# A change to a kernel

A Trainium2 kernel in raw Bass. Each change is traced through the code before it is run; then its result is given, and at the end why.

## The inputs

From the reference program:

~~~python
kernel_name = 'mk_metaformer_d4_conv_nchw256_r4_406051'
~~~

The reference program's inputs, by name, type and shape:

~~~text
x: float32 [8, 64, 16, 16]
L0_conv_Wq: float32 [64, 64]
L0_conv_bq: float32 [64]
L0_conv_Wk: float32 [64, 64]
L0_conv_bk: float32 [64]
L0_conv_Wv: float32 [128, 64]
L0_conv_bv: float32 [128]
L0_conv_Wf: float32 [64, 64]
L0_conv_bf: float32 [64]
L0_conv_bn_gamma: float32 [64]
L0_conv_bn_beta: float32 [64]
L0_conv_bn_mean: float32 [64]
L0_conv_bn_var: float32 [64]
L0_ffn_router_w: float32 [8, 64]
L0_ffn_w1: float32 [8, 64, 64]
L0_ffn_b1: float32 [8, 64]
L0_ffn_w2: float32 [8, 64, 64]
L0_ffn_b2: float32 [8, 64]
L1_conv_qkv_w: float32 [192, 64]
L1_conv_qkv_b: float32 [192]
L1_conv_fc_w: float32 [4, 4]
L1_conv_fc_b: float32 [4]
L1_conv_ln_g: float32 [16]
L1_conv_ln_b: float32 [16]
L1_conv_proj_w: float32 [64, 64]
L1_conv_proj_b: float32 [64]
L1_ffn_gate_w: float32 [64, 16]
L1_ffn_gate_b: float32 [16]
L1_ffn_w1: float32 [16, 64, 128]
L1_ffn_w2: float32 [16, 64, 128]
L1_ffn_w3: float32 [16, 128, 64]
L2_conv_phi_w: float32 [24, 256]
L2_conv_phi_b: float32 [24]
L2_conv_rms_w: float32 [256]
L2_conv_alpha_pre: float32 [1]
L2_conv_alpha_post: float32 [1]
L2_conv_alpha_res: float32 [1]
L2_conv_conv_w: float32 [64, 64, 3, 3]
L2_conv_conv_b: float32 [64]
L2_ffn_router_w: float32 [8, 64]
L2_ffn_w1: float32 [8, 64, 64]
L2_ffn_b1: float32 [8, 64]
L2_ffn_w2: float32 [8, 64, 64]
L2_ffn_b2: float32 [8, 64]
L3_conv_codebook: float32 [256, 64]
L3_ffn_gate_w: float32 [64, 8]
L3_ffn_gate_b: float32 [8]
L3_ffn_W1: float32 [8, 64, 128]
L3_ffn_b1: float32 [8, 128]
L3_ffn_W2: float32 [8, 128, 64]
L3_ffn_b2: float32 [8, 64]
~~~

## The kernel

This version passes the check below. Parts that the changes do not touch are left out, as marked.

~~~python
import concourse.bass as bass
from concourse import mybir
from contextlib import ExitStack
B, C, H, W = 8, 64, 16, 16
P = 128
NT = B * H * W // P
HALF = NT // 2
NPIX = H * W
DILS = (1, 2, 4, 8)
PADX = 8
CODES = 256
EPS_C, EPS_T = 1e-6, 1e-5
MOE = [dict(E=8, D2=64, act="gelu", skip=True, norm=True, swiglu=False),
       dict(E=16, D2=128, act="silu", skip=False, norm=True, swiglu=True),
       dict(E=8, D2=64, act="gelu", skip=True, norm=True, swiglu=False),
# ... lines 16 to 22 stand in the diff
    "r": [("rw0", P, 8), ("rw1", P, 16), ("rw2", P, 8), ("rw3", P, 8), ("gb1", P, 16), ("gb3", P, 8),
          ("b1_0", P, 4), ("b1_2", P, 4), ("b1_3", P, 8), ("b2_0", 16, 64), ("b2_2", 16, 64), ("b2_3", 16, 64),
          ("rank8", P, 8), ("rank16", P, 16)],
    "l1": [("qkvw", P, 192), ("qkvb", P, 192), ("shift", P, 8 * P), ("fcrep", P, 4), ("fcb", P, 64), ("fcmask", P, 64),
           ("lng", P, 1), ("lnb", P, P), ("projw", P, 64), ("projb", P, 64)],
    "l2": [("samebatch", P, P), ("phi", 64, 96), ("rms", 64, 4), ("phib", P, 24), ("alpha", P, 24),
           ("convw", P, 576), ("convb", P, 64), ("cbT", P, CODES), ("first64", P, 1)],
    "w2": [("w2_0", P, 256), ("w2_2", P, 256)],
    "m0": [("w1_0", P, 512)],
    "m1": [("w1_1", P, 2048), ("wu_1", P, 2048), ("w2_1", P, 1024)],
    "m2": [("w1_2", P, 512)],
    "m3": [("w1_3", P, 1024), ("w2_3", P, 512)],
}
STAGED = ("m0", "m1", "m2", "m3")
WSCALE = 64.0
# ... lines 38 to 51 stand in the diff
def pack_columns(spec):
    at, where = 0, {}
    for name, rows, cols in spec:
        where[name] = (at, rows, cols)
        at += cols
    return where, at
def metaformer(nc: bass.Bass, dram, codebook, out):
    fp32, fp16, i32, u32 = mybir.dt.float32, mybir.dt.float16, mybir.dt.int32, mybir.dt.uint32
    ALU = mybir.AluOpType
    ACT = mybir.ActivationFunctionType
    AX = mybir.AxisListType.X
    ctx = ExitStack()
    with ctx:
        def sb(name, shape, dt=fp32):
            return ctx.enter_context(nc.sbuf_tensor(name, shape, dt))
        def sem(name):
            return ctx.enter_context(nc.semaphore(name))
        packs, K = {}, {}
        kvx_mem = sb("kvx_mem", [P, 3 * (NT + 2 * PADX) * 2 * C])
# ... lines 71 to 76 stand in the diff
            else:
                packs[pk] = sb("pack_" + pk, [P, width])[:, :]
            for name, (at, rows, cols) in where.items():
                K[name] = packs[pk][0:rows, at:at + cols]
        where, width = pack_columns(HALF_PACK)
        packs["half"] = sb("pack_half", [P, width], fp16)[:, :]
        for name, (at, rows, cols) in where.items():
            K[name] = packs["half"][0:rows, at:at + cols]
        at, _, cols = where["sel0"]
        K["sel0_rows"] = packs["half"][0:P, at:at + cols]
        WH, WL = {}, {}
        for _, name in SPLIT + [("", "mix"), ("", "projs")]:
# ... lines 89 to 91 left out
        res = sb("res", [P, NT, C])
        base = sb("base", [P, NT, C])
        xn = sb("xn", [P, NT, C])
        xt = sb("xt", [P, NT, 2, C], fp16)
        xs = sb("xs", [P, NT * P], fp16)
# ... lines 97 to 99 left out
        veps = sb("veps", [P, 64])
        rstd = sb("rstd", [P, 64])
        seed = sb("seed", [P, 64], i32)
        step_part = sb("step_part", [P, 64])
# ... lines 104 to 109 stand in the diff
        kvs = sb("kvs", [P, 64])
        gsum = sb("gsum", [P, 4])
        lg_mem = sb("lg_mem", [P, NT * 72])
        bdc = lg_mem[:, 0:512].rearrange("p (j b c) -> p j b c", j=4, b=16)
        bdg = lg_mem[:, 512:1024].rearrange("p (j b c) -> p j b c", j=4, b=16)
        eg = big[:, 2048:3072].rearrange("p (j n) -> p j n", j=4)
        qkg = big[:, 3072:4096].rearrange("p (j n) -> p j n", j=4)
# ... lines 117 to 120 left out
        q1 = sb("q1", [P, NT, C])
        kvx = kvx_mem[:, :].rearrange("p (r x a c) -> p r x a c", r=3, a=2, c=C)
# ... lines 123 to 126 left out
        lm = sb("lm", [P, P])
        ls = sb("ls", [P, P])
        stk = q1
        mix = sb("mix", [64 * 2, 64])
# ... lines 131 to 136 stand in the diff
        zrow = sb("zrow", [1, 512], fp16)
        xsum = sb("xsum", [P, 64])
        pooled = sb("pooled", [P, 64])
        pooledT = sb("pooledT", [64, P])
# ... lines 141 to 147 left out
        cb2 = big[:, 1024:1024 + CODES]
# ... lines 149 to 154 left out
        zq = kvx_mem[:, NT * CODES:NT * (CODES + C)].rearrange("p (t c) -> p t c", c=C)
# ... lines 156 to 162 left out
        cT = sb("cT", [P, NT * P], fp16)
# ... lines 164 to 171 left out
        acc_out = big[:, 0:512].rearrange("p (a n) -> p a n", a=2)
        b2low = sb("b2low", [16, 65])
        b2both = sb("b2both", [16, 64], fp16)
        bank = [ctx.enter_context(nc.psum_tensor(f"bank{i}", [P, 512], fp32)) for i in range(8)]
# ... lines 176 to 182 stand in the diff
            "logit_product logit_summed value_product tap_row_summed kv1_out kv1_in shift_out shift_in att_sub att_exp mix_set mix_out pb_out pbias_in "
            "cent_ready fsq_ready proj_out "
            "pads_set stack_T stack_act xsum_ready pool_out phis_ready poolT_in co_out cz_ready "
# ... lines 186 to 192 stand in the diff
        def spreads(m):
            return chunks * sum(units[a] for a in SPREAD if a < m)
        def added_before(m):
            return chunks * sum(units[a] for a in DIRECT if a < m)
        def low_on_pool(m, k):
            return MOE[m]["swiglu"] or k % 2 == 1
        def lows(m, k, pool):
# ... lines 200 to 205 stand in the diff
        slots = [big[:, 768 * n:768 * n + 768] for n in range(6)] + \
                [pool_prod[:, 768 * n:768 * n + 768] for n in range(3)]
        logit_slots = [slots[4 + n % 4] for n in range(4)] + slots[0:4] + [slots[4 + n % 4] for n in range(4)]
        def taps(r, i, a, c0, c1):
            first = kvx[:, r, PADX - DILS[i]:PADX - DILS[i] + NT, a, c0:c1]
            (part, parts), (tile, tiles), (one, cols) = first.ap
            return bass.AP(first.tensor, first.offset,
# ... lines 213 to 219 stand in the diff
                t = slice(4 * c, 4 * c + 4)
                sp.dma_start(out[:, t, :], res[:, t, :]).then_inc(S["stored"], 16)
            sp.wait_ge(S["stored"], 16 * chunks)
        @block.gpsimd
        def _(pool):
            def scale_weights(names):
                for name in names:
                    pool.wait_ge(loaded[PACK_OF[name]], 16)
                    if name not in POOL_SCALED:
                        pool.wait_ge(S["weight_high"], HIGHS.index(name) + 1)
                    nc.gpsimd.tensor_scalar(K[name], K[name], WSCALE, 1.0, ALU.mult, ALU.mult)\
                        .then_inc(S["weight_scaled"], 1)
            def weight_lows(names):
                for name in names:
                    pool.wait_ge(S["weight_high"], HIGHS.index(name) + 1)
                    cols = K[name].shape[1]
                    pool.wait_ge(S["weight_scaled"], POOL_LOWS.index(name) + 1)
                    for at in range(0, cols, SPLIT_COLS):
                        part = slice(at, min(at + SPLIT_COLS, cols))
                        last = nc.gpsimd.tensor_tensor(WL[name][:, part], K[name][:, part], WH[name][:, part],
                                                       ALU.subtract)
                    last.then_inc(S["weight_low_pool"], 1)
            nc.gpsimd.memset(zrow[:, :], 0.0).then_inc(S["consts_set"], 1)
            nc.gpsimd.memset(probe[:, :], 0.0).then_inc(S["consts_set"], 1)
# ... lines 244 to 251 stand in the diff
                for k in range(chunks * units[m]):
                    if low_on_pool(m, k):
                        n = first_unit[m] + k
# ... lines 255 to 266 left out
            scale_weights(["convw", "cbT"])
            weight_lows(["convw", "cbT"])
# ... lines 269 to 275 left out
            nc.gpsimd.tensor_tensor(base[:, :, :], res[:, :, :],
                                    cbs[:, :].unsqueeze(1).broadcast_to([P, NT, C]), ALU.add)\
# ... lines 278 to 280 left out
            nc.gpsimd.tensor_tensor(base[:, :, :], base[:, :, :], fx[:, :, :], ALU.add).then_inc(S["conv_added"], 1)
# ... lines 282 to 289 left out
        def _(act):
            for pk in ("c0", "half", "c1", "m0", "l1", "m2", "w2"):
                act.dma_start(packs[pk], dram[pk]).then_inc(loaded[pk], 16)
            def high(name, c, src=xn):
                act.wait_ge(S["src_ready"], chunks * SPL.index(name) + c + 1)
                nc.scalar.activation(xt[:, 4 * c:4 * c + 4, 0, :], src[:, 4 * c:4 * c + 4, :], ACT.Copy)\
                    .then_inc(S["high_ready"], 1)
            def split(name, between=None):
                src = {"stk": stk, "fln": fx}.get(name, xn)
                for c in range(2 if name in AFTER_MOE else 0, chunks):
                    high(name, c, src)
                if between:
                    between()
                if name in TRN:
                    act.wait_ge(S["halves_T"], 2 * TRN.index(name) + 1)
                    nc.scalar.activation(xs[:, 0:1024], bank[6][:, :].bitcast(fp16), ACT.Copy)\
                        .then_inc(S["chan_act"], 1)
# ... lines 307 to 313 left out
            def load_table(function):
                act.wait_ge(S["consts_set"], 2)
                nc.scalar.activation(probe[:, 1:2], probe[:, 0:1], function)
            def moe(m):
                cfg = MOE[m]
                E = cfg["E"]
# ... lines 320 to 328 left out
                N = chunks * units[m]
                if m == 3:
                    for k in range(N):
# ... lines 332 to 335 left out
                        for dst, done in ((g, "act_out"), (gh, "unit_high")):
                            nc.scalar.activation(dst[:, n % DEPTH, :], bank[k % 4][:, :], ACT.Gelu,
                                                 bias=K["b1_3"][:, k % units[m]:k % units[m] + 1],
                                                 scale=1 / WSCALE).then_inc(S[done], 1)
                    return
                if m in SPREAD:
                    for k in range(N):
# ... lines 343 to 346 left out
                        nc.scalar.activation(g[:, n % DEPTH, :], bank[k % 4][:, :], ACT.Gelu,
                                             bias=K[f"b1_{m}"][:, k % units[m]:k % units[m] + 1],
                                             scale=1 / WSCALE).then_inc(S["act_out"], 1)
# ... lines 350 to 352 left out
                    high(f"ln{2 * m + 2}", 0)
                    high(f"ln{2 * m + 2}", 1)
                    return
                for k in range(N + LAG + 1):
                    n = first_unit[m] + k
                    if k == N - 5:
                        high(f"ln{2 * m + 2}", 0)
                    if k == N - 3:
                        high(f"ln{2 * m + 2}", 1)
                    if k < N:
# ... lines 363 to 365 left out
                        nc.scalar.activation(g[:, n % DEPTH, :], bank[k % 2][:, :], ACT.Silu, scale=1 / WSCALE)\
                            .then_inc(S["act_out"], 1)
                    if HIGH_LAG <= k < N + HIGH_LAG:
                        n -= HIGH_LAG
                        act.wait_ge(S["weighted"], n + 1)
                        nc.scalar.activation(gh[:, n % DEPTH, :], gw[:, n % DEPTH, :], ACT.Copy)\
                            .then_inc(S["unit_high"], 1)
            def weight_high(name):
                if name in POOL_SCALED:
                    act.wait_ge(S["weight_scaled"], POOL_SCALED.index(name) + 1)
                else:
                    act.wait_ge(loaded[PACK_OF[name]], 16)
                nc.scalar.activation(WH[name], K[name], ACT.Copy, scale=1.0 if name in POOL_SCALED else WSCALE)\
# ... lines 379 to 395 stand in the diff
                nc.scalar.activation(qC[:, 4 * j:4 * j + 4, :], bank[6 + j][:, :], ACT.Copy)\
                    .then_inc(S["q_chan"], 1)
            act.wait_ge(S["gmax_ready"], 1)
# ... lines 399 to 402 left out
            split("ln1")
            act.wait_ge(loaded["r"], 16)
            act.wait_ge(S["weight_low_pool"], len(POOL_SCALED))
# ... lines 406 to 408 left out
            split("ln2")
            for n, (i, r) in enumerate(SHIFTS):
                act.wait_ge(S["shift_out"], n + 1)
                for kv in range(2):
                    nc.scalar.activation(kvx[:, r, PADX:PADX + NT, kv, 16 * i:16 * i + 16],
                                         bank[4 + n % 4][:, :].rearrange("p (x a c) -> p x a c", a=2, c=16)[:, :, kv, :],
                                         ACT.Copy).then_inc(S["shift_in"], 1)
# ... lines 416 to 419 left out
            split("stk")
            for h in range(2):
                act.wait_ge(S["cent_ready"], h + 1)
                nc.scalar.activation(fq[:, 8 * h:8 * h + 8, :], fx[:, 8 * h:8 * h + 8, :], ACT.Square)\
                    .then_inc(S["fsq_ready"], 1)
            split("fln")
            split("ln3")
            moe(1)
            load_table(ACT.Exp)
            split("ln4")
            for x in range(NT):
# ... lines 431 to 435 left out
                nc.scalar.activation(stack[:, :, x, :], bank[2 + x % 4][:, 0:3 * P].rearrange("p (r t) -> p r t", r=3),
                                     ACT.Copy).then_inc(S["stack_act"], 1)
            act.wait_ge(S["post_ready"], 1)
            for h in range(2):
                act.wait_ge(S["conv_out"], h + 1)
                nc.scalar.activation(fx[:, 8 * h:8 * h + 8, :], bank[h][:, :].rearrange("p (x c) -> p x c", c=C),
                                     ACT.Copy, scale=sc[:, 5:6]).then_inc(S["conv_scaled"], 1)
# ... lines 443 to 459 left out
        def _(dve):
# ... lines 461 to 468 left out
            def row(ap, n):
                return ap.unsqueeze(1).broadcast_to([ap.shape[0], n] + list(ap.shape[1:]))
            def rsqrt(dst, src, n):
                bits = seed[:, 0:n]
                seq(V.tensor_scalar(bits, src.bitcast(i32), 1, None, ALU.arith_shift_right))
                seq(V.tensor_scalar(dst.bitcast(i32), bits, -1.0, float(0x5F1FFFF9), ALU.mult, ALU.add))
                tmp, part = bits.bitcast(fp32), step_part[:, 0:n]
                seq(V.scalar_tensor_tensor(tmp, dst, -0.703952253, dst, ALU.mult, ALU.mult))
                seq(V.tensor_tensor(tmp, tmp, src, ALU.mult))
                seq(V.scalar_tensor_tensor(dst, tmp, 1.68191391, dst, ALU.add, ALU.mult))
                V.scalar_tensor_tensor(tmp, dst, -1.0, dst, ALU.mult, ALU.mult)
                seq(V.tensor_scalar_mul(part, dst, 3.0 / 8))
                seq(V.tensor_tensor(tmp, tmp, src, ALU.mult))
                seq(V.scalar_tensor_tensor(tmp, tmp, 10.0 / 3, tmp, ALU.add, ALU.mult))
                seq(V.scalar_tensor_tensor(dst, tmp, 5.0, part, ALU.add, ALU.mult))
            def low(name, c, src=xn):
                t = slice(4 * c, 4 * c + 4)
                dve.wait_ge(S["high_ready"], chunks * SPL.index(name) + c + 1)
                V.tensor_tensor(xt[:, t, 1, :], src[:, t, :], xt[:, t, 0, :], ALU.subtract)\
                    .then_inc(S["low_ready"], 1)
            def split(name):
                src = {"stk": stk, "fln": fx}.get(name, xn)
                for c in range(2 if name in AFTER_MOE else 0, chunks):
                    low(name, c, src)
                if name in TRN:
                    dve.wait_ge(S["halves_T"], 2 * TRN.index(name) + 2)
                    V.tensor_copy(xs[:, 1024:2048], bank[7][:, :].bitcast(fp16)).then_inc(S["chan_vec"], 1)
            def stats(src, x0, x1, eps, signal=False):
                for x in range(x0, x1):
                    last = V.bn_stats(bst[:, x, :], src[:, x, :])
                    if x == x0 and signal:
                        last.then_inc(S["norm_begun"], 1)
                seq(last)
                st, t = bst[:, x0:x1, :], slice(x0, x1)
                V.tensor_tensor(mean[:, t], st[:, :, 1], st[:, :, 4], ALU.add)
                V.tensor_tensor(gap[:, t], st[:, :, 1], st[:, :, 4], ALU.subtract)
                seq(V.tensor_tensor(veps[:, t], st[:, :, 2], st[:, :, 5], ALU.add))
                V.tensor_scalar_mul(mean[:, t], mean[:, t], 0.5)
                V.scalar_tensor_tensor(gap[:, t], gap[:, t], 0.25, gap[:, t], ALU.mult, ALU.mult)
                seq(V.tensor_scalar(veps[:, t], veps[:, t], 1.0 / C, eps, ALU.mult, ALU.add))
                seq(V.tensor_tensor(veps[:, t], veps[:, t], gap[:, t], ALU.add))
# ... lines 510 to 514 left out
            def early_norm(step):
# ... lines 516 to 553 left out
                else:
                    x = slice(4 * (step - 22), 4 * (step - 22) + 4)
                    V.tensor_tensor(xn[:, x, :], xn[:, x, :], bc(rstd[:, x], C), ALU.mult).then_inc(S["src_ready"], 1)
# ... lines 557 to 564 left out
            def ln(s, src, eps):
                x0 = 8 if f"ln{s}" in AFTER_MOE else 0
                stats(src, x0, NT, eps, signal=True)
                rsqrt(rstd[:, x0:NT], veps[:, x0:NT], NT - x0)
                normed(src, x0, NT)
                dve.wait_ge(S["src_ready"], chunks * SPL.index(f"ln{s}") + chunks)
                if s == 6:
                    code_distance(0)
                split(f"ln{s}")
# ... lines 574 to 577 left out
            def routing(m):
                cfg = MOE[m]
                E = cfg["E"]
# ... lines 581 to 657 left out
                V.tensor_copy(cT[0:2 * E, 1024:2048], bank[5][0:2 * E, :].bitcast(fp16)).then_inc(S["comb_vec"], 1)
            def moe(m):
                cfg = MOE[m]
                routing(m)
                U = units[m]
                N = chunks * U
# ... lines 664 to 670 left out
            def turned_units(m):
                U, N = units[m], chunks * units[m]
# ... lines 673 to 722 left out
                dve.wait_ge(S["src_ready"], chunks * SPL.index(f"ln{2 * m + 2}") + 2)
# ... lines 724 to 727 left out
            def add_output(m, j):
                U = units[m]
# ... lines 730 to 738 left out
            def gated_units(m):
                U, N, n0 = units[m], chunks * units[m], first_unit[m]
                for k in range(N + LAG + 1):
                    if k < N:
                        dve.wait_ge(S["act_out"], n0 + k + 1)
# ... lines 744 to 756 left out
                    if k == LAG + 2 * U + 24:
                        dve.wait_ge(S["src_ready"], chunks * SPL.index(f"ln{2 * m + 2}") + 2)
                        low(f"ln{2 * m + 2}", 0)
                    if k == LAG + 2 * U + 26:
                        low(f"ln{2 * m + 2}", 1)
                dve.wait_ge(S["out_added"], added_before(m) + N)
            def plain_units(m):
                N, n0 = chunks * units[m], first_unit[m]
                for k in range(N + PLAIN_LAG):
                    if k < N and not low_on_pool(m, k):
                        n = n0 + k
# ... lines 768 to 772 left out
            def mix_weights():
                dve.wait_ge(loaded["l1"], 16)
                seq(V.tensor_tensor(mix[:, :].rearrange("p (t c) -> p t c", c=16),
                                    K["fcmask"].rearrange("p (t c) -> p t c", c=16), bc(K["fcrep"], 16), ALU.mult))
                for h in range(2):
                    q = slice(64 * h, 64 * h + 64)
                    last = V.tensor_tensor(mix[q, :], mix[q, :], K["ident"][q, 64 * h:64 * h + 64], ALU.add)
                seq(last)
            def projection_weights():
                seq(V.tensor_scalar_mul(projs[:, :], K["projw"], K["lng"]))
                for name, a in (("mix", mix[:, :]), ("projs", projs[:, :])):
                    seq(V.tensor_scalar_mul(WH[name], a, WSCALE))
                    V.scalar_tensor_tensor(WL[name], a, WSCALE, WH[name], ALU.mult, ALU.subtract)\
                        .then_inc(S["mix_set"], 1)
            def last_bias():
                V.tensor_scalar_mul(b2both[:, :], K["b2_3"], WSCALE)
                V.tensor_scalar_add(b2low[:, 64:65], K["headmask"][0:16, 0:1], -1.0)
                seq(V.tensor_scalar_mul(b2low[:, 0:64], K["b2_3"], WSCALE))
                V.scalar_tensor_tensor(b2both[:, :], b2both[:, :], b2low[:, 64:65], b2low[:, 0:64], ALU.mult, ALU.add)\
                    .then_inc(S["b2_both"], 1)
            def phi_sums():
                dve.wait_ge(loaded["l2"], 16)
                seq(V.tensor_tensor(phig[:, :, :], K["phi"].rearrange("p (k n) -> p k n", n=4), row(K["rms"], 24),
# ... lines 796 to 802 stand in the diff
                    V.scalar_tensor_tensor(WL[name], K[name], WSCALE, WH[name], ALU.mult, ALU.subtract)\
                        .then_inc(S["weight_low_vec"], 1)
# ... lines 805 to 818 stand in the diff
            qk = qkv[:, :, 0:P].rearrange("p t (a c) -> p t a c", a=2)
            rq = ms[:, :].rearrange("p (t a) -> p t a", a=2)
            for a, dst in ((1, qk[:, :, 1, :]), (0, q1[:, :, :])):
                for t in (slice(0, HALF), slice(HALF, NT)):
                    V.tensor_tensor(dst[:, t, :], qk[:, t, a, :], bc(rq[:, t, a], 64), ALU.mult)\
                        .then_inc(S["qk_normed"], 1)
            seq(V.tensor_scalar_add(small[:, :], K["bnv"], 1e-5))
            rsqrt(bns[:, :], small[:, :], 64)
# ... lines 827 to 832 left out
            dve.wait_ge(S["kv_out"], 1)
            seq(V.tensor_tensor(kvm[:, :, :], bank[4][:, :].rearrange("p (j c) -> p j c", c=P),
                                row(K["headmask"], 4), ALU.mult))
            seq(V.tensor_reduce(kvc[:, :, :], kvm[:, :, :].rearrange("p j (g c) -> p j c g", c=16), AX, ALU.add))
            flat = kvc[:, :, :].rearrange("p j c -> p (j c)")
            V.tensor_tensor(kvs[:, :], flat, flat, ALU.mult).then_inc(S["kv_sq"], 1)
            dve.wait_ge(S["kvn_out"], 1)
            seq(V.tensor_scalar_add(veps[:, :], bank[5][:, 0:64], 1e-8))
            rsqrt(kvs[:, :], veps[:, :], 64)
            seq(V.tensor_tensor(flat, flat, kvs[:, :], ALU.mult))
            seq(V.tensor_reduce(gsum[:, :], kvc[:, :, 8:16], AX, ALU.add))
            blocks = row(bc(K["blockmask"], 8), 4)
# ... lines 845 to 848 left out
            weight_lows(["w2_1", "rw0", "w1_0", "qkvw", "rw1", "rw2"])
            dve.wait_ge(S["gate_out"], 1)
            for j in range(2):
                last = V.tensor_reduce(small[:, 2 * j:2 * j + 2],
                                       bank[2 + j][:, :].rearrange("p (a c) -> p a c", c=NPIX), AX, ALU.max)
            seq(last)
            V.tensor_scalar_mul(small[:, 4:8], small[:, 0:4], -1.0 / 128).then_inc(S["gmax_ready"], 1)
            weight_lows(["w1_2", "rw3"])
# ... lines 857 to 865 left out
            dve.wait_ge(loaded["c1"], 16)
# ... lines 867 to 876 left out
            dve.wait_ge(loaded["r"], 16)
            dve.wait_ge(S["src_ready"], chunks * SPL.index("ln1") + chunks)
# ... lines 879 to 965 left out
            dve.wait_ge(S["src_ready"], chunks * SPL.index("stk") + chunks)
# ... lines 967 to 989 left out
            for c in range(chunks):
                q = slice(16 * c, 16 * c + 16)
                V.tensor_tensor(f3[:, q, :], f3[:, q, :], bc(rstd[:, q], 16), ALU.mult).then_inc(S["src_ready"], 1)
            dve.wait_ge(S["src_ready"], chunks * SPL.index("fln") + chunks)
# ... lines 994 to 1003 left out
            V.tensor_reduce(xsum[:, :], xn[:, :, :].rearrange("p x c -> p c x"), AX, ALU.add).then_inc(S["xsum_ready"], 1)
# ... lines 1005 to 1064 left out
            dve.wait_ge(S["src_ready"], chunks * SPL.index("ln7") + chunks)
# ... lines 1066 to 1068 left out
        def _(pe):
            T = nc.tensor
            ident = K["ident"]
            def transposed(name):
                for j in range(2):
                    if name in AFTER_MOE:
                        pe.wait_ge(S["acc_in"], chunks * SPREAD.index(AFTER_MOE.index(name)) + 3 + j)
                    for x in range(8):
                        if x % 4 == 0:
                            pe.wait_ge(S["low_ready"], chunks * SPL.index(name) + 2 * j + x // 4 + 1)
                        mm = T.transpose(bank[6 + j][:, :].bitcast(fp16)[:, P * x:P * x + P],
                                         xt[:, 8 * j + x, :, :].rearrange("p a c -> p (a c)"), K["identh"])
                    mm.then_inc(S["halves_T"], 1)
            def chan_ready(name):
                pe.wait_ge(S["chan_act"], TRN.index(name) + 1)
                pe.wait_ge(S["chan_vec"], TRN.index(name) + 1)
            def project(dst, x, name):
                T.matmul(dst, xs[:, P * x:P * x + P], WH[name], start=True, stop=False)
                return T.matmul(dst, xs[:, P * x:P * x + P], WL[name], start=False, stop=True)
            def keep_warm(n, unused=7):
                for _ in range(n):
                    T.matmul(bank[unused][:, :], xs[:, 0:P], xs[:, 0:512], start=True, stop=True)
            def warm_for_norm(s, n):
                pe.wait_ge(S["norm_begun"], s + 1)
                keep_warm(n, unused=2)
            def split_weights(name):
                if name in POOL_LOWS:
                    pe.wait_ge(S["weight_low_pool"], POOL_LOWS.index(name) + 1)
                else:
                    pe.wait_ge(S["weight_low_vec"], VEC_LOWS.index(name) + 1)
            def moe(m):
                cfg = MOE[m]
                E, U = cfg["E"], units[m]
                sel = K["sel3" if m == 3 else "sel0"]
                N = chunks * U
                n0 = first_unit[m]
                ahead = 0 if cfg["swiglu"] else 1
                early_units = 2 if cfg["swiglu"] else 4
                def first(k):
# ... lines 1108 to 1118 left out
                    for name, dst in names:
                        T.matmul(dst[:, :], WH[name][:, P * un:P * un + P], x, start=True, stop=False)
                        mm = T.matmul(dst[:, :], WL[name][:, P * un:P * un + P], x, start=False, stop=True)
                    mm.then_inc(S["h_out"], 1)
# ... lines 1123 to 1128 left out
                def second(k):
# ... lines 1130 to 1138 left out
                    for part, a in ((gh, 0), (gl, 1)):
# ... lines 1140 to 1142 left out
                        for t in range(4):
                            for b, w in ((0, WH), (1, WL)):
                                mm = T.matmul(out_bank[:, 64 * t:64 * t + 64],
# ... lines 1146 to 1150 left out
                    mm.then_inc(S["second_out"], 1)
                def tile_pairs(ap):
                    return ap.rearrange("p (u h k) -> p h u k", h=2, k=P)
                def turned_second(k):
# ... lines 1155 to 1165 left out
                    for h in range(2):
                        mm = T.matmul(acc[64 * h:64 * h + 64, 0:256], K[f"w2_{m}"][:, 64 * un:64 * un + 64],
                                      tile_pairs(gw[:, n % DEPTH, :])[:, h], start=False, stop=(un == U - 1),
                                      skip_group_check=True)
                    mm.then_inc(S["second_out"], 1)
                def turn_back(c):
                    done = SPREAD.index(m) * chunks + c
                    pe.wait_ge(S["acc_copied"], done + 1)
                    for u in range(2):
                        mm = T.transpose(bank[6 + c % 2][:, 256 + P * u:256 + P * u + P],
                                         acc_out[:, c % 2, P * u:P * u + P], ident)
                    mm.then_inc(S["acc_T"], 1)
# ... lines 1178 to 1180 left out
                else:
                    split_weights(f"w1_{m}")
                    pe.wait_ge(loaded["w2"], 16)
                for x in range(NT):
                    mm = project(bank[5][:, E * x:E * x + E], x, f"rw{m}")
                mm.then_inc(S["logits_out"], 1)
                for k in range(early_units):
                    first(k)
                keep_warm(12)
                if m in SPREAD:
                    for j in range(2):
                        pe.wait_ge(S["comb_ready"], 2 * SPREAD.index(m) + j + 1)
                        for x in range(8):
                            mm = T.transpose(bank[4 + j][0:2 * E, :].bitcast(fp16)[:, P * x:P * x + P],
                                             c2[:, 8 * j + x, 0:2 * E], K["identh"])
                        mm.then_inc(S["comb_T"], 1)
                    keep_warm(6)
# ... lines 1198 to 1208 left out
                if m in SPREAD:
                    pe.wait_ge(S["consts_set"], 5)
# ... lines 1211 to 1223 left out
                    return
                for k in range(N + LAG):
                    if early_units <= k + ahead < N:
# ... lines 1227 to 1245 stand in the diff
                for e in range(2):
                    for h in range(2):
                        tt = 2 * (2 * j + e) + h
                        mm = T.matmul(bank[4][64 * h:64 * h + 64, P * j:P * j + P], qkv[:, tt, 64:128],
                                      qkv[:, tt, 128:256], start=(j == 0 and e == 0), stop=(j == 3 and e == 1),
                                      skip_group_check=True)
            mm.then_inc(S["kv_out"], 1)
            for i in range(HALF):
                if i % 4 == 0:
                    pe.wait_ge(S["qk_normed"], 3 + i // 4)
                if i == 4:
                    pe.wait_ge(S["kv_sq"], 1)
                    T.matmul(bank[5][:, 0:64], K["headmean"], kvs[:, :], start=True, stop=True)\
                        .then_inc(S["kvn_out"], 1)
                mm = T.transpose(bank[6 + i // 4][:, P * (i % 4):P * (i % 4) + P],
                                 q1[:, 2 * i:2 * i + 2, :], ident)
# ... lines 1262 to 1275 stand in the diff
                for x in range(8):
                    for h in range(2):
                        q = slice(64 * h, 64 * h + 64)
                        mm = T.matmul(bank[j][q, 64 * x:64 * x + 64],
# ... lines 1280 to 1286 stand in the diff
            transposed("ln2")
            pe.wait_ge(S["mix_set"], 2)
            T.matmul(bank[4][:, 0:64], K["lnb"][0:64, :], K["projw"][0:64, :], start=True, stop=True)\
                .then_inc(S["pb_out"], 1)
            chan_ready("ln2")
            split_weights("qkvw")
            for n in range(8):
                if n >= 4:
                    pe.wait_ge(S["kv1_in"], n - 3)
                for e in range(2):
                    mm = project(bank[n % 4][:, 192 * e:192 * e + 192], 2 * n + e, "qkvw")
                mm.then_inc(S["kv1_out"], 1)
            keep_warm(8, unused=5)
# ... lines 1300 to 1308 left out
            keep_warm(10, unused=3)
            pe.wait_ge(S["logit_product"], 4)
            products = big[:, 0:3072].rearrange("p (i g c) -> p i g c", i=4, c=8)
            for c in range(8):
                mm = T.matmul(bank[0][:, 0:384], ident, products[:, :, :, c], start=(c == 0), stop=(c == 7))
            mm.then_inc(S["logit_summed"], 1)
            for m in range(9):
                pe.wait_ge(S["value_product"], m + 1)
                for s in range(3):
                    mm = T.matmul(bank[2 + m // 3][:, 0:256], ident, slots[m % 6][:, 256 * s:256 * s + 256],
                                  start=(m % 3 == 0 and s == 0), stop=(m % 3 == 2 and s == 2))
                mm.then_inc(S["tap_row_summed"], 1)
            for name, weight, done in (("stk", "mix", "mix_out"), ("fln", "projs", "proj_out")):
                if name == "stk":
                    keep_warm(8, unused=5)
                else:
                    pe.wait_ge(S["fsq_ready"], 1)
                    keep_warm(12, unused=2)
                transposed(name)
                chan_ready(name)
                for x in range(NT):
                    mm = project(bank[x // 8][:, 64 * (x % 8):64 * (x % 8) + 64], x, weight)
                mm.then_inc(S[done], 1)
# ... lines 1332 to 1335 left out
            pe.wait_ge(S["low_ready"], chunks * SPL.index("ln4") + chunks)
# ... lines 1337 to 1359 left out
            for x in range(NT):
                pe.wait_ge(S["stack_act"], x + 1)
                for x0, x1 in ((max(x - 1, 0), min(x + 2, 8)), (max(x - 1, 8), min(x + 2, NT))):
                    if x0 >= x1:
                        continue
                    dst = bank[x0 // 8][:, 64 * (x0 % 8):64 * (x0 % 8) + 64 * (x1 - x0)]
                    for r in range(3):
                        for w in (WH, WL):
                            taps = w["convw"][:, 192 * r + 64 * (x0 - x + 1):192 * r + 64 * (x1 - x + 1)]
                            mm = T.matmul(dst, stack[:, r, x, :], taps, start=False, stop=(x == NT - 1),
                                          skip_group_check=True)
                if x in (8, NT - 1):
                    mm.then_inc(S["conv_out"], 1)
            warm_for_norm(5, 18)
            transposed("ln5")
            moe(2)
            warm_for_norm(6, 14)
            transposed("ln6")
            chan_ready("ln6")
            split_weights("cbT")
            pe.wait_ge(S["consts_set"], 3)
            for n in range(8):
                if n >= 4:
                    pe.wait_ge(S["nd_ready"], 2 * (n - 3))
                for x in (2 * n, 2 * n + 1):
# ... lines 1385 to 1387 left out
                    for w in (WH, WL):
                        mm = T.matmul(dst, xs[:, P * x:P * x + P], w["cbT"], start=False, stop=(w is WL))
                mm.then_inc(S["dot_out"], 1)
            warm_for_norm(7, 16)
            transposed("ln7")
            moe(3)
def kernel(**inputs):
    import numpy as np
    import concourse.bacc as bacc
    from concourse.bass_utils import run_bass_kernel_spmd
    v = {k: np.asarray(a) for k, a in inputs.items()}
    two = lambda a: np.concatenate([a, a], axis=0)
    every = lambda a: np.broadcast_to(a, (P,) + a.shape)
# ... lines 1401 to 1412 stand in the diff
    parts["rank8"] = every(np.arange(8, 0, -1, dtype=np.float32))
    parts["rank16"] = every(np.arange(16, 0, -1, dtype=np.float32))
    for m, s in ((0, "L0_ffn_"), (2, "L2_ffn_")):
        parts[f"rw{m}"] = two(v[s + "router_w"].T)
        parts[f"w1_{m}"] = two(v[s + "w1"].transpose(1, 0, 2).reshape(64, 512))
        parts[f"b1_{m}"] = v[s + "b1"].reshape(4, P).T
        parts[f"w2_{m}"] = v[s + "w2"].reshape(4, P, 64).transpose(1, 0, 2).reshape(P, 256)
        parts[f"b2_{m}"] = two(v[s + "b2"])
    parts["rw1"], parts["gb1"] = two(v["L1_ffn_gate_w"]), every(v["L1_ffn_gate_b"])
    parts["w1_1"] = two(v["L1_ffn_w1"].transpose(1, 0, 2).reshape(64, 2048))
    parts["wu_1"] = two(v["L1_ffn_w2"].transpose(1, 0, 2).reshape(64, 2048))
    parts["w2_1"] = v["L1_ffn_w3"].transpose(1, 0, 2).reshape(P, 1024)
    parts["rw3"], parts["gb3"] = two(v["L3_ffn_gate_w"]), every(v["L3_ffn_gate_b"])
    parts["w1_3"] = two(v["L3_ffn_W1"].transpose(1, 0, 2).reshape(64, 1024))
    parts["b1_3"] = v["L3_ffn_b1"].T
    parts["w2_3"] = v["L3_ffn_W2"].transpose(1, 0, 2).reshape(P, 512)
    parts["b2_3"] = two(v["L3_ffn_b2"])
    parts["qkvw"], parts["qkvb"] = two(v["L1_conv_qkv_w"].T), every(v["L1_conv_qkv_b"])
    b, y = np.arange(P) // H, np.arange(P) % H
    shift = [(b[:, None] == b[None, :]) & (y[:, None] == y[None, :] + r * d) for d in DILS for r in (-1, 1)]
    parts["shift"] = np.stack(shift, axis=1).astype(np.float32).reshape(P, 8 * P)
    parts["fcrep"] = two(np.repeat(v["L1_conv_fc_w"].T, 16, axis=0))
    parts["fcb"] = every(np.repeat(v["L1_conv_fc_b"], 16))
    ch = np.arange(64) % 16
    parts["fcmask"] = two((ch[:, None] == ch[None, :]).astype(np.float32))
    parts["lng"] = np.tile(v["L1_conv_ln_g"], 8)[:, None]
    parts["lnb"] = np.broadcast_to(np.tile(v["L1_conv_ln_b"], 8)[:, None], (P, P))
    parts["projw"], parts["projb"] = two(v["L1_conv_proj_w"].T), every(v["L1_conv_proj_b"])
    parts["samebatch"] = (b[:, None] == b[None, :]).astype(np.float32)
    parts["phi"] = v["L2_conv_phi_w"].reshape(24, 4, 64).transpose(2, 0, 1).reshape(64, 96)
    parts["rms"] = v["L2_conv_rms_w"].reshape(4, 64).T
    parts["phib"] = every(v["L2_conv_phi_b"])
    parts["alpha"] = every(np.concatenate([np.repeat(v["L2_conv_alpha_" + n], k)
                                           for n, k in (("pre", 4), ("post", 4), ("res", 16))]))
    parts["convw"] = two(v["L2_conv_conv_w"].transpose(1, 2, 3, 0)[:, :, ::-1, :].reshape(64, 576))
    parts["convb"] = every(v["L2_conv_conv_b"])
    parts["cbT"] = two(v["L3_conv_codebook"].T)
    parts["first64"] = (np.arange(P) < 64).astype(np.float32)[:, None]
    parts["blockmask"] = (np.arange(P)[:, None] // 8 == np.arange(16)[None, :]).astype(np.float32)
    parts["identh"] = np.eye(P)
    parts["rowshift"] = np.concatenate([(b[:, None] == b[None, :]) & (y[:, None] == y[None, :] + r)
                                        for r in (-1, 0, 1)], axis=1)
    for name, E, per, size in (("sel0", 8, 2, 1.0), ("sel3", 8, 1, 1.0)):
        expert = np.arange(E // per * P) // (P // per)
        parts[name] = (np.tile(np.arange(E), 2)[:, None] == expert[None, :]) * size
# ... lines 1458 to 1465 left out
    for pk, spec in PACKS.items():
# ... lines 1467 to 1477 left out
~~~

## The check

Each version is built for the chip and then run in the instruction-level simulator with its race detector on. The run must end, and the outputs must be finite and agree with the reference within bounds. A version can fail by a data race, a semaphore race, a deadlock, NaN or inf, wrong values, a read of memory that it has not written, or a refusal by the build. The simulator fills memory that was never written with NaN and refuses most reads of bytes that still belong to an earlier tile. The race detector takes semaphore waits and drains, with what follows from them, as order. Queue order serves between TensorE's matmuls and transposes, except in the row-tile case below; on another engine it does not order a compute instruction's write after an earlier compute instruction's read, whatever the distance. It also counts as data races, when nothing orders them, two engines on one PSUM bank and 32-partition quadrant, reads included; two matmuls from different row tiles of one tiling mode into one bank and quadrant; and two Pool instructions in which different Q7 cores both read or both write the same 16 partitions, the cores being counted from each operand's start partition. A wait on an engine's compute instruction covers its earlier compute instructions. Most reads of SBUF or PSUM bytes last written under another tensor's name are refused, padding included.

## Change 1, to the kernel above

~~~diff
--- before.py
+++ after.py
@@ -16,7 +16,8 @@
        dict(E=8, D2=128, act="gelu", skip=False, norm=False, swiglu=False)]
 PACKS = {
     "x": [("xT", P, NT * C)],
-    "c0": [("wqkv", P, 256), ("bqkv", P, 256), ("ident", P, P), ("headmask", P, 128),
+    "xc": [("xC", P, NT * C)],
+    "c0": [("wqkv", P, 256), ("center", P, P), ("bqkv", P, 256), ("ident", P, P), ("headmask", P, 128),
            ("headmean", P, P), ("blockmask", P, 16), ("wf", P, 64), ("bf", P, 64), ("bng", P, 64), ("bnb", P, 64),
            ("bnm", P, 64), ("bnv", P, 64)],
     "c1": [("xR", P, NT * C)],
@@ -38,14 +39,14 @@
 CSCALE = 16.0
 SPREAD = [0, 2]
 DIRECT = [1, 3]
-SPLIT = [("c0", "wqkv"), ("r", "rw0"), ("m0", "w1_0"), ("l1", "qkvw"), ("r", "rw1"), ("m1", "w1_1"),
+SPLIT = [("r", "rw0"), ("m0", "w1_0"), ("l1", "qkvw"), ("r", "rw1"), ("m1", "w1_1"),
          ("m1", "wu_1"), ("m1", "w2_1"), ("l2", "convw"), ("r", "rw2"), ("m2", "w1_2"), ("l2", "cbT"),
          ("r", "rw3"), ("m3", "w1_3"), ("m3", "w2_3")]
 SPLIT_COLS = 512
 PACK_OF = {name: pk for pk, name in SPLIT}
-HIGHS = ["wqkv", "w1_1", "wu_1", "w2_1", "rw0", "w1_0", "qkvw", "rw1", "rw2", "w1_2", "rw3", "w1_3", "w2_3",
+HIGHS = ["w1_1", "wu_1", "w2_1", "rw0", "w1_0", "qkvw", "rw1", "rw2", "w1_2", "rw3", "w1_3", "w2_3",
          "convw", "cbT"]
-POOL_SCALED = ["wqkv", "w1_1", "wu_1"]
+POOL_SCALED = ["w1_1", "wu_1"]
 POOL_LOWS = POOL_SCALED + ["convw", "cbT"]
 VEC_LOWS = [name for name in HIGHS if name not in POOL_LOWS]
 HALF_PACK = [("identh", P, P), ("rowshift", P, 3 * P), ("sel0", 16, 4 * P), ("sel3", 16, 8 * P)]
@@ -71,6 +72,8 @@
         staged_at = NT * 256
         for pk, spec in PACKS.items():
             where, width = pack_columns(spec)
+            if pk == "xc":
+                continue
             if pk in STAGED:
                 packs[pk] = kvx_mem[:, staged_at:staged_at + width]
                 staged_at += width
@@ -104,6 +107,8 @@
         qkv = kvx_mem[:, 0:NT * 256].rearrange("p (t c) -> p t c", c=256)
         big = sb("big", [P, 2 * 2304])
         qC = sb("qC", [P, HALF, P])
+        packs["xc"] = base[:, :, :].rearrange("p t c -> p (t c)")
+        K["xC"] = packs["xc"]
         ms = sb("ms", [P, 32])
         kvm = sb("kvm", [P, 4, P])
         kvc = sb("kvc", [P, 4, 16])
@@ -131,6 +136,7 @@
         projs = sb("projs", [P, 64])
         pbias = sb("pbias", [P, 64])
         fx = sb("fx", [P, NT, C])
+        wc = fx[:, 0:4, :].rearrange("p t c -> p (t c)")
         fq = qC[:, :, :].rearrange("p i (t c) -> p (i t) c", c=C)
         stack = kvx_mem[:, 0:3 * NT * P // 2].bitcast(fp16).rearrange("p (r x t) -> p r x t", r=3, t=P)
         probe = sb("probe", [1, 2])
@@ -176,7 +182,7 @@
         loaded = {pk: sem("loaded_" + pk) for pk in packs}
         S = {n: sem(n) for n in (
             "vec_step src_ready high_ready low_ready halves_T chan_act chan_vec weight_scaled weight_high weight_low_pool weight_low_vec "
-            "consts_set qkv_out qkv_in sq_ready qk_normed q_T q_chan kv_out kv_sq "
+            "consts_set centred wc_in qkv_out qkv_in sq_ready qk_normed q_T q_chan kv_out kv_sq "
             "norm_begun kvn_out heads_ready gate_out gmax_ready gexp_ready gated wf_in wf_out "
             "logits_out sub_ready exp_ready comb_ready comb_T comb_act comb_vec b2_ready "
             "h_out act_out cb_out weighted out_added routed b2_both acc_copied acc_T skip_added unit_high unit_low_vec unit_low_pool second_out acc_in "
@@ -186,7 +192,7 @@
             "ce_ready post_ready bias_added conv_out conv_scaled conv_added cb_sq norm_out norm_set z_squared zz_ready dot_out nd_ready max_ready idx_ready gathered0 gathered1 gathered2 gathered3 stored").split()}
         block = ctx.enter_context(nc.Block())
         chunks = 4
-        SPL = ["ln0", "ln1", "ln2", "stk", "fln", "ln3", "ln4", "ln5", "ln6", "ln7"]
+        SPL = ["ln1", "ln2", "stk", "fln", "ln3", "ln4", "ln5", "ln6", "ln7"]
         TRN = [x for x in SPL if x != "ln4"]
         units = [m["E"] * m["D2"] // P for m in MOE]
         first_unit = [chunks * sum(units[:m]) for m in range(4)]
@@ -200,6 +206,7 @@
             before = sum(low_on_pool(a, b) == pool for a in DIRECT if a < m for b in range(chunks * units[a]))
             return before + sum(low_on_pool(m, b) == pool for b in range(k + 1))
         AFTER_MOE = ("ln2", "ln4", "ln6")
+        QKV_TILES = [0, 8, 2, 10, 4, 12, 6, 14]
         LOGIT_ORDER = [(r, i) for r in (1, 0, 2) for i in range(4)]
         SUMMED_BY_TENSOR = 0
         SHIFTS = [(i, r) for r in (0, 2) for i in range(4)]
@@ -213,7 +220,7 @@
                            [[part, parts], [DILS[i] * tile, 3], [tile, tiles], [one, cols]])
         @block.sync
         def _(sp):
-            for pk in ("x", "r", "m1", "l2", "m3"):
+            for pk in ("x", "xc", "r", "m1", "l2", "m3"):
                 sp.dma_start(packs[pk], dram[pk]).then_inc(loaded[pk], 16)
             for c in range(chunks):
                 sp.wait_ge(S["out_added"], added_before(3) + units[3] * (c + 1))
@@ -244,8 +251,6 @@
             nc.gpsimd.memset(minus[:, :], -WSCALE / 2).then_inc(S["consts_set"], 1)
             nc.gpsimd.memset(cT[:, :], 0.0).then_inc(S["consts_set"], 1)
             nc.gpsimd.memset(b2s[:, :, :], 0.0).then_inc(S["consts_set"], 1)
-            scale_weights(["wqkv"])
-            weight_lows(["wqkv"])
             scale_weights(["w1_1", "wu_1"])
             weight_lows(["w1_1", "wu_1"])
             def unit_lows(m):
@@ -379,17 +384,18 @@
                     .then_inc(S["weight_high"], 1)
             def square(n):
                 act.wait_ge(S["qkv_in"], n + 1)
-                nc.scalar.activation(big[:, 256 * n:256 * n + 256].rearrange("p (t c) -> p t c", c=P),
-                                     qkv[:, 2 * n:2 * n + 2, 0:P], ACT.Square).then_inc(S["sq_ready"], 1)
-            weight_high("wqkv")
-            split("ln0")
+                t = QKV_TILES[n]
+                nc.scalar.activation(big[:, P * t:P * t + 256].rearrange("p (t c) -> p t c", c=P),
+                                     qkv[:, t:t + 2, 0:P], ACT.Square).then_inc(S["sq_ready"], 1)
+            act.wait_ge(S["centred"], 1)
+            nc.scalar.activation(wc[:, :], bank[5][:, 0:256], ACT.Copy).then_inc(S["wc_in"], 1)
             weight_high("w1_1")
             square(0)
             square(1)
             weight_high("wu_1")
             for n in range(2, 8):
                 square(n)
-            for name in HIGHS[3:]:
+            for name in HIGHS[2:]:
                 weight_high(name)
             for j in range(2):
                 act.wait_ge(S["q_T"], j + 1)
@@ -796,7 +802,8 @@
                                     ALU.mult))
                 V.tensor_reduce(phis[:, :], phig[:, :, :], AX, ALU.add).then_inc(S["phis_ready"], 1)
             dve.wait_ge(loaded["x"], 16)
-            ln(0, K["xT"].rearrange("p (t c) -> p t c", c=C), EPS_C)
+            stats(K["xT"].rearrange("p (t c) -> p t c", c=C), 0, NT, EPS_C, signal=True)
+            rsqrt(rstd[:, 0:NT], veps[:, 0:NT], NT)
             def weight_lows(names):
                 for name in names:
                     dve.wait_ge(S["weight_high"], HIGHS.index(name) + 1)
@@ -805,14 +812,17 @@
             dve.wait_ge(loaded["c0"], 16)
             for n in range(8):
                 dve.wait_ge(S["qkv_out"], n + 1)
-                V.scalar_tensor_tensor(qkv[:, 2 * n:2 * n + 2, :],
-                                       bank[n % 4][:, :].rearrange("p (t c) -> p t c", c=256), 1 / WSCALE,
-                                       row(K["bqkv"], 2), ALU.mult, ALU.add).then_inc(S["qkv_in"], 1)
-                if n in (4, 6, 7):
-                    n0, n1 = {4: (0, 3), 6: (3, 6), 7: (6, 8)}[n]
-                    dve.wait_ge(S["sq_ready"], n1)
-                    last = V.tensor_reduce(veps[:, 4 * n0:4 * n1],
-                                           big[:, 256 * n0:256 * n1].rearrange("p (t c) -> p t c", c=64), AX, ALU.add)
+                t0 = QKV_TILES[n]
+                for e in range(2):
+                    last = V.scalar_tensor_tensor(qkv[:, t0 + e, :], bank[n % 4][:, 256 * e:256 * e + 256],
+                                                  rstd[:, t0 + e:t0 + e + 1], K["bqkv"], ALU.mult, ALU.add)
+                last.then_inc(S["qkv_in"], 1)
+                if n in (4, 5, 7):
+                    for tiles in {4: (0,), 5: (8,), 7: (4, 12)}[n]:
+                        dve.wait_ge(S["sq_ready"], {0: 3, 8: 4, 4: 7, 12: 8}[tiles])
+                        last = V.tensor_reduce(veps[:, 2 * tiles:2 * tiles + 8],
+                                               big[:, P * tiles:P * tiles + 512].rearrange("p (t c) -> p t c", c=64),
+                                               AX, ALU.add)
             seq(last)
             seq(V.tensor_scalar(veps[:, 0:32], veps[:, 0:32], 1.0 / 64, 1e-8, ALU.mult, ALU.add))
             rsqrt(ms[:, :], veps[:, 0:32], 32)
@@ -1227,19 +1237,27 @@
                         first(k + ahead)
                     if k >= LAG:
                         second(k - LAG)
+            def warm_on_zeros(n, unused):
+                for _ in range(n):
+                    T.matmul(bank[unused][:, :], cT[:, 0:P], cT[:, 0:512], start=True, stop=True)
+            pe.wait_ge(S["consts_set"], 4)
+            warm_on_zeros(18, 6)
+            pe.wait_ge(loaded["c0"], 16)
+            T.matmul(bank[5][:, 0:256], K["center"], K["wqkv"], start=True, stop=True).then_inc(S["centred"], 1)
+            pe.wait_ge(loaded["xc"], 16)
+            pe.wait_ge(S["wc_in"], 1)
+            for n in range(0, 8, 2):
+                if n >= 4:
+                    pe.wait_ge(S["qkv_in"], n - 2)
+                for e in range(2):
+                    for h in range(2):
+                        q, t = slice(64 * h, 64 * h + 64), QKV_TILES[n] + e
+                        mm = T.matmul(bank[n % 4 + h][:, 256 * e:256 * e + 256], K["xC"][q, P * t:P * t + P], wc[q, :],
+                                      start=True, stop=True)
+                        if e == 1:
+                            mm.then_inc(S["qkv_out"], 1)
             pe.wait_ge(loaded["half"], 16)
-            for _ in range(16):
-                T.matmul(bank[2][:, 0:3 * P], K["identh"], K["rowshift"], start=True, stop=True)
-            transposed("ln0")
-            chan_ready("ln0")
-            split_weights("wqkv")
-            for n in range(8):
-                if n >= 4:
-                    pe.wait_ge(S["qkv_in"], n - 3)
-                for e in range(2):
-                    mm = project(bank[n % 4][:, 256 * e:256 * e + 256], 2 * n + e, "wqkv")
-                mm.then_inc(S["qkv_out"], 1)
-            keep_warm(22, unused=5)
+            warm_on_zeros(22, 5)
             for j in range(4):
                 if j % 2 == 0:
                     pe.wait_ge(S["qk_normed"], j // 2 + 1)
@@ -1262,14 +1280,14 @@
                 if i % 4 == 3:
                     mm.then_inc(S["q_T"], 1)
             pe.wait_ge(S["q_chan"], 2)
-            keep_warm(14, unused=7)
+            warm_on_zeros(14, 7)
             for n, (bd, b0) in enumerate(((bdg, 2), (bdc, 0))):
                 pe.wait_ge(S["heads_ready"], n + 1)
                 for j in range(4):
                     mm = T.matmul(bank[b0 + j // 2][:, 256 * (j % 2):256 * (j % 2) + 256], bd[:, j, :, :].rearrange("p a c -> p (a c)"),
                                   qC[:, 2 * j:2 * j + 2, :], start=True, stop=True)
                 mm.then_inc(S["gate_out"], 1)
-            keep_warm(10, unused=7)
+            warm_on_zeros(10, 7)
             pe.wait_ge(S["gated"], 4)
             pe.wait_ge(S["wf_in"], 1)
             for j in range(2):
@@ -1280,7 +1298,8 @@
                                       qkg[q, :, :].rearrange("p j (y x) -> p (j y) x", x=W)[:, :, 8 * j + x],
                                       wfs[q, :], start=True, stop=True, skip_group_check=True)
                 mm.then_inc(S["wf_out"], 1)
-            warm_for_norm(1, 20)
+            pe.wait_ge(S["norm_begun"], 2)
+            warm_on_zeros(20, 2)
             transposed("ln1")
             moe(0)
             warm_for_norm(2, 14)
@@ -1401,12 +1420,14 @@
     x = v["x"]
     parts = {"ident": np.eye(P, dtype=np.float32)}
     parts["xT"] = x.reshape(2, 4, C, 2, P).transpose(4, 1, 3, 0, 2).reshape(P, NT * C)
+    parts["xC"] = parts["xT"].reshape(P, 2, HALF, C).transpose(1, 3, 2, 0).reshape(P, HALF * P)
     parts["xR"] = x.transpose(0, 2, 3, 1).reshape(P, NT * C)
     parts["wqkv"] = two(np.concatenate([v["L0_conv_Wq"].T, v["L0_conv_Wk"].T, v["L0_conv_Wv"].T], axis=1))
     parts["bqkv"] = every(np.concatenate([v["L0_conv_bq"], v["L0_conv_bk"], v["L0_conv_bv"]]))
     head = np.arange(64) // 8
     parts["headmask"] = two((head[:, None] == np.arange(128)[None, :] // 16).astype(np.float32))
     parts["headmean"] = (np.arange(P)[:, None] // 8 == np.arange(P)[None, :] // 8).astype(np.float32) / np.float32(8)
+    parts["center"] = np.kron(np.eye(2), np.eye(64) - 1 / 64).astype(np.float32)
     parts["wf"] = two(v["L0_conv_Wf"].T)
     for name, src in (("bf", "bf"), ("bng", "bn_gamma"), ("bnb", "bn_beta"), ("bnm", "bn_mean"), ("bnv", "bn_var")):
         parts[name] = every(v["L0_conv_" + src])
~~~

### Trace

1. Hunks in order.
- PACKS gains "xc" (xC, 1024 columns); c0 gains "center" (128 columns).
- SPLIT, HIGHS and POOL_SCALED lose wqkv.
- packs["xc"] and K["xC"] become views of `base`; `wc` is a view of `fx[:, 0:4, :]` (256 columns).
- Semaphores `centred` and `wc_in` are added; SPL loses "ln0"; QKV_TILES is added; SP also loads xc.
- Pool drops the wqkv scale and low.
- ACT: `square` is indexed by QKV_TILES, the ln0 split is replaced by a copy of bank 5 to wc, and `HIGHS[2:]` replaces `[3:]`.
- DVE: `stats`+`rsqrt` replace `ln(0)`; the qkv evacuation is per tile with scalar rstd; the reduces are regrouped.
- PE: zero-warmers on cT, a centering matmul into bank 5, fp32 qkv matmuls into banks 0-3, and `norm_begun` 2.
- Host: xC and center arrays.

2. Is the algebra kept? The old path normalised x, then multiplied by wqkv scaled by 64 and divided by 64. The new one uses wc = center.T @ wqkv, where center is block-diagonal `np.eye(64) - 1 / 64`. That is symmetric, so x·wc is (x − mean)·W. The evacuation multiplies by rstd of the same tile and adds bqkv. wqkv is no longer scaled by Pool, and `1 / WSCALE` is gone with it. The values agree.

3. Is xC laid out as the matmul reads it? xT is [p, t, c]. `.reshape(P, 2, HALF, C).transpose(1, 3, 2, 0)` gives partition 64a+c and column 128i+p for tile t = 8a+i. PE reads `K["xC"][q, P * t:P * t + P]` with t = QKV_TILES[n]+e for n = 0, 2, 4, 6, so t runs 0..7; h=1 gives tile t+8. Bank n%4+1 then holds tiles 8, 9 for n=0, and DVE at n=1 writes t0=8, 9. The last pair, n=6, has tiles 6, 7 in bank 2 and 14, 15 in bank 3; DVE n=7 uses t0=14. The indexing holds, and the largest column is 1024.

4. Is each new matmul legal? Both operands are fp32 in SBUF and start at partition 64h. The output is [128, 256] fp32, half a bank. h=0 and h=1 are different row tiles and the bank rule between row tiles applies: `bank[n % 4 + h]` puts them in different banks. Bank 0 and bank 2 only ever see row tile 0 here, banks 1 and 3 only row tile 1. Every group is start and stop, so e=1's start clears bits but leaves e=0's data, as the Trainium skill's PSUM page says first_mm clears bits and not data.

5. qkv_out: each even n increments twice at e=1, h=0 then h=1; total 8. DVE n=0 waits 1, after e=0 and e=1 of bank 0. DVE n=1 waits 2. PE completes matmuls in program order per the TensorE page. Reuse: n=4 waits `qkv_in` 2, when banks 0 and 1 have been read; n=6 waits 4 for banks 2 and 3. No DVE read shares a bank with a PE write.

6. Bank 5: PE writes the centering result; ACT waits `centred` 1 and copies; PE waits `wc_in` 1 before the qkv matmuls and before `warm_on_zeros(22, 5)`. The copy has no concurrent writer. The wc bytes are written and read through the same tensor, fx.

7. Is cT written before the warmers? Pool memsets zrow, probe, minus, cT, b2s count 1..5, so `consts_set` 4 covers cT. The later routing overwrite of cT follows comb_T transposes, which PE issues after all these warmers. Old `keep_warm` read xs, which is now first written for ln1; the first remaining `keep_warm` is in moe(0), behind its projections, which read xs themselves. The warmers' banks 6, 5, 7, 7, 2 lose no reader: the later ones stand behind `q_chan` 2 and `norm_begun` 2, as before.

8. Squares: n=0..7 write tiles 0, 8, 2, 10, 4, 12, 6, 14. The reduce for tiles 0-3 needs n=0, 2, and it waits sq_ready 3. Tiles 8-11 need n=1, 3: waits 4. Tiles 4-7 need n=4, 6: waits 7. Tiles 12-15 need n=5, 7: waits 8. Outputs veps[2t:2t+8] cover 0..31 once, in (t a) order as `rq` expects. The qkv_in increment of n=2 is issued before the sq_ready wait at n=4, so ACT's square(2) is not held.

9. Is rstd safe? `rsqrt` ends in `seq(...)`, so the pointer scalar is settled, which matters because the VectorE page warns that a [P,1] scalar is read stale without a wait. The instruction has one PSUM input and bqkv from SBUF, loaded under `loaded["c0"]`. The next write of rstd comes after `seq(last)` on the final reduce, which covers these reads. The old reads of veps in rsqrt are closed by its seq steps before the reduces write veps.

10. Which orders vanished with the removed wqkv chain? PE's wait on weight_low_pool used to put Pool's b2s memset before DVE's later work. Now ACT's `weight_high("w1_1")` waits weight_scaled 1, a Pool instruction after all memsets; square(0) follows it and DVE waits sq_ready. The order survives. ident is covered by PE's `loaded["c0"]`; identh by the kept `loaded["half"]`.

11. Counters: HIGHS starts w1_1, wu_1, so `HIGHS[2:]` starts at w2_1. convw's low waits weight_scaled 3, and Pool's third scale is convw. src_ready, high_ready and halves_T drop by ln0's share while SPL.index and TRN.index drop by one. norm_begun still receives ln0's signal, so 2 means ln1 has begun.

12. Deadlock? ACT issues its DMAs, then waits centred; that needs c0 and the memsets only. PE needs xc from SP, whose queue has no earlier wait. w1_1's scale needs m1, also unconditional. No cycle appears.

13. Does anything write base or fx too early? The printed base and fx writes come in later layers. DVE has passed qkv_out 8 by its later lines, so a write after that is ordered. Some lines of those stretches are left out and are not guessed at. Space: center adds 512 bytes per partition, while the fp16 halves of wqkv go away.

14. Weighing: no fault was reached. The riskiest access is xC in base, read by PE; `pe.wait_ge(loaded["xc"], 16)` and the DVE waits on qkv_out close it on both sides. The version is expected to pass.

Verdict before the run: it passes the check (chance of passing: 88 in 100).

### Result

The version passed the check.

## Why change 1 passed

A near version read memory that it had not written, or went out of bounds:

~~~text
RuntimeError: Attempt to read data for sbuf tensor xs (id: 51) accessed memory that's uninitialized
~~~

From that version to this one:

~~~diff
--- before.py
+++ after.py
@@ -1299,5 +1299,6 @@
                                       wfs[q, :], start=True, stop=True, skip_group_check=True)
                 mm.then_inc(S["wf_out"], 1)
-            warm_for_norm(1, 20)
+            pe.wait_ge(S["norm_begun"], 2)
+            warm_on_zeros(20, 2)
             transposed("ln1")
             moe(0)
~~~

The easiest break is PE reading `xs` too early. The removed ACT `split("ln0")` and the removed DVE `ln(0, ...)`, which called `split`, were the first writers of `xs`, in columns 0:1024 and 1024:2048. Without them the first writes come with ln1, after `transposed("ln1")`.

`keep_warm` reads `xs[:, 0:P]` and `xs[:, 0:512]`, and `warm_for_norm` calls it. The near version kept `warm_for_norm(1, 20)` ahead of `transposed("ln1")`. Its message names `xs` as uninitialized, and the differing lines replace only that call, which pins the reader.

Here the wait is written out as `pe.wait_ge(S["norm_begun"], 2)` and the filler is `warm_on_zeros(20, 2)`, which reads `cT`. Pool's memset of `cT` is the fourth `consts_set` increment, and PE has waited `pe.wait_ge(S["consts_set"], 4)`. The fillers at 22, 14 and 10 were changed in the same way. The next `keep_warm` is in `moe(0)`, after projections that read `xs` themselves.

The deciding rule is the check's: a matmul's read of memory that was never written is refused. In the earlier kernel `warm_for_norm(1, 20)` was safe because ln0 had filled `xs`.

On a chip. No chip run of this version is shown, and a pass in the simulator leaves that open.

The trace in hindsight. The forecast was right. Step 7 decided it: `xs` is now first written for ln1, and the fillers before that read `cT`, covered by `consts_set` 4. The recounts hold: `qkv_out` totals 8, the reduces wait `sq_ready` 3, 4, 7 and 8, and the memsets count 1 to 5. Step 14 names xC in `base` as the riskiest access; the near version's failure fell on the `xs` filler that step 7 closed. Step 13 left later writes of `base` and `fx` partly open because lines are left out; the pass settles these for the simulator only. Step 7's ordering inside `moe(0)` also leans on left-out waits before its projections.

To carry over. When a change removes the first producer of a buffer, list every remaining reader ahead of the next write, including filler matmuls reached through helpers such as `warm_for_norm`, whose results are unused.
